# A change to a kernel

A Trainium2 kernel in raw Bass. Each change is traced through the code before it is run; then its result is given, and at the end why.

## The inputs

From the reference program:

~~~python
kernel_name = 'mk_gnn_preln_d4_gnn_r32_9dc3d6'
~~~

The reference program's inputs, by name, type and shape:

~~~text
x: float32 [3125, 128]
src: int32 [50000]
dst: int32 [50000]
edge_attr_256: float32 [50000, 256]
edge_weight: float32 [50000]
edge_weight1: float32 [50000, 1]
L0_gnn_W1: float32 [128, 128]
L0_gnn_Wt1: float32 [1, 128]
L0_gnn_a_src1: float32 [1, 8, 16]
L0_gnn_a_trg1: float32 [1, 8, 16]
L0_gnn_a_tp1: float32 [1, 8, 16]
L0_gnn_b1: float32 [128]
L0_gnn_Wskip1: float32 [128, 128]
L0_gnn_W2: float32 [128, 128]
L0_gnn_Wt2: float32 [1, 128]
L0_gnn_a_src2: float32 [1, 1, 128]
L0_gnn_a_trg2: float32 [1, 1, 128]
L0_gnn_a_tp2: float32 [1, 1, 128]
L0_gnn_b2: float32 [128]
L1_gnn_Ws: float32 [3, 128, 128]
L1_gnn_bs: float32 [3, 128]
L1_gnn_bn_gamma: float32 [512]
L1_gnn_bn_beta: float32 [512]
L1_gnn_Wout: float32 [512, 128]
L1_gnn_bout: float32 [128]
L2_gnn_W: float32 [256, 128]
L2_gnn_b: float32 [128]
L3_gnn_W_mix: float32 [128, 128]
L3_gnn_log_scale: float32 []
L3_gnn_filter_w: float32 []
L3_gnn_filter_b: float32 []
~~~

## The kernel

This version passes the check below. Parts that the changes do not touch are left out, as marked.

~~~python
import concourse.bass as bass
from concourse import mybir
from contextlib import ExitStack
dt = mybir.dt
F32, I32, BF16 = dt.float32, dt.int32, dt.bfloat16
ALU = mybir.AluOpType
ACT = mybir.ActivationFunctionType
AX = mybir.AxisListType
P = 128
N, E, F = 3125, 50000, 128
NT = -(-N // P)
NP = NT * P
LAST = N - (NT - 1) * P
G = 4
GS = G * P
U = 8
NG = -(-((E + NT * (P - 1)) // P) // (G * U)) * U
T = NG * G
TR = [(t, min(P, T - t)) for t in range(0, T, P)]
# ... lines 20 to 54 left out
    def sb(self, name, shape, d=F32):
        return self.ctx.enter_context(self.nc.sbuf_tensor(f"{self.name}_{name}", shape, d))
# ... lines 57 to 67 left out
        block = ph.block()
# ... lines 69 to 85 left out
HOLD = {"pairs": 8, "source": 6, "norm": 6}
# ... lines 87 to 89 left out
class AttrFetch:
    def __init__(self, nc, C, ph, a, kind, first):
        self.nc, self.C, self.kind, self.first = nc, C, kind, first
# ... lines 93 to 96 left out
    def gather(self, pool, k):
        n = self.first + k
        side, slot, turn = "DS"[n // NG], k % HOLD[self.kind], k // HOLD[self.kind]
# ... lines 100 to 125 left out
class Sorter:
    def __init__(self, nc, ph, C, side, ncol, rec, ntile, count, rec_dram):
        self.nc, self.C, self.ncol = nc, C, ncol
        self.rec, self.ntile, self.count, self.rec_dram = rec, ntile, count, rec_dram
        def sb(name, shape, d=F32):
            return ph.sb(name + side, shape, d)
# ... lines 132 to 148 left out
        self.p_w = [ph.ps(f"p_w{side}{q}", [P, 512]) for q in range(2)]
# ... lines 150 to 153 left out
        (self.chain, self.oh_made, self.ranked, self.taken, self.addr_ready, self.low_ready, self.counted,
         self.pad_stored, self.pads, self.rec_loaded, self.r_ready) = (ph.sem(x + side) for x in names.split())
        self.scattered = [ph.sem(f"scattered{side}{u}") for u in range(AHEAD)]
# ... lines 157 to 183 left out
    def rank(self, V, dve):
# ... lines 185 to 187 left out
        for b in range(NT):
# ... lines 189 to 191 left out
            nc.vector.tensor_tensor(self.tmp[:], self.cum[:, 0:n], self.p_w[b % 2][:, 0:n], ALU.add).then_inc(self.taken, 1)
# ... lines 193 to 209 left out
        V.stt(self.slot[:], self.slot[:], float(T), self.tmp[:], ALU.mult, ALU.add)
# ... lines 211 to 227 left out
    def prefixes(self, pe):
        nc, n = self.nc, self.ncol
        for b in range(NT):
# ... lines 231 to 233 left out
            nc.tensor.matmul(self.p_w[b % 2][:, 0:n], self.C.before16[:], self.ohb[:, b, :], start=True, stop=True)
            nc.tensor.matmul(self.p_t[b % 2][:, 0:n], self.C.ones16[:], self.ohb[:, b, :], start=True, stop=True).then_inc(self.ranked, 1)
    def count_nodes(self, pe):
        nc = self.nc
        for i in range(self.blocks):
            pe.wait_ge(self.low_ready, i + 1)
            for k in range(min(CB, self.ncol - i * CB)):
                c = i * CB + k
                last = nc.tensor.matmul(self.p_cnt[:], self.low[:, i % 2, k, :], self.ohb[:, :, c],
                                        start=(c == 0), stop=(c == self.ncol - 1))
            last.then_inc(self.counted, 1)
def sort_by_target(nc, C, a, rec, ntile, count, rec_dram):
    with Phase(nc, "sortD") as ph:
        j = Sorter(nc, ph, C, "D", CC, rec, ntile, count, rec_dram)
        keyi = ph.sb("keyi", [P, CC], I32)
        otheri = ph.sb("otheri", [P, CC], I32)
        w1f = ph.sb("w1f", [P, CC])
# ... lines 251 to 257 stand in the diff
        @block.sync
        def _(sp):
            sp.wait_ge(filled, 1)
            for to, frm in ((keyi, a["dst"]), (otheri, a["src"]), (w1f, a["edge_weight1"]), (wf, a["edge_weight"])):
                sp.dma_start(to[:, 0:EC], frm[0:EC * P].rearrange("(p c) -> p c", p=P)).then_inc(loaded, 16)
                sp.dma_start(to[0:ER, EC:EC + 1], frm[EC * P:E].unsqueeze(1)).then_inc(loaded, 16)
            j.pads_out(sp)
            sp.wait_ge(blanked, 1)
# ... lines 266 to 270 left out
            for k, (t, n) in enumerate(TR):
                sp.dma_start(C.loc["D"][t:t + n, :], loct[0:n, k, :]).then_inc(loc_stored, 16)
            sp.wait_ge(loc_stored, 16 * len(TR))
        @block.gpsimd
        def _(pool):
            nc.gpsimd.iota(C.tile_iota[:], [[1, T]], base=0, channel_multiplier=0,
# ... lines 277 to 288 left out
        def _(dve):
# ... lines 290 to 307 left out
            for k, (t, n) in enumerate(TR):
                last = nc.vector.tensor_copy(loct[0:n, k, :], p_tr[0:n, k, :])
            last.then_inc(tr_done, 1)
        @block.tensor
        def _(pe):
            j.prefixes(pe)
            j.count_nodes(pe)
            pe.wait_ge(j.rec_loaded, 16)
            for k, (t, n) in enumerate(TR):
                last = nc.tensor.transpose(p_tr[0:n, k, :], j.rec[:, t:t + n, 1], C.ident[:])
            last.then_inc(tr_ready, 1)
def sort_by_source(nc, C, rec, ntile, count, rec_dram):
    with Phase(nc, "sortS") as ph:
        j = Sorter(nc, ph, C, "S", T, rec, ntile, count, rec_dram)
        recd = C.rec["D"]
        block = ph.block()
        @block.sync
        def _(sp):
            j.pads_out(sp)
            j.records_in(sp)
            sp.wait_ge(j.rec_loaded, 16)
        @block.gpsimd
        def _(pool):
            j.scatter(pool, 1)
        @block.vector
        def _(dve):
# ... lines 334 to 343 left out
            V.link(nc.vector.tensor_copy(j.tmp[:], C.nt["D"][:]))
# ... lines 345 to 353 left out
        def _(pe):
            j.prefixes(pe)
            j.count_nodes(pe)
def list_items(nc, C, rec, key_src, key_dst, key_keep, places):
    with Phase(nc, "items") as top:
        loc_t = top.sb("loc_t", [P, 4, P], BF16)
        dl_t = top.sb("dl_t", [P, 4, P], BF16)
        dt_t = top.sb("dt_t", [P, 4, P], BF16)
# ... lines 362 to 368 stand in the diff
            loc = ph.sb("loc", [P, T])
            ntf = ph.sb("ntf", [P, T])
            real = ph.sb("real", [P, T])
            di = ph.sb("di", [P, 2, T], I32)
            p_tr = [ph.ps(f"p_tr{q}", [P, 4, P]) for q in range(4)]
            chain, prepared, turned, taken, loc_stored = (
                ph.sem(x) for x in ("chain", "prepared", "turned", "taken", "loc_stored"))
            block = ph.block()
            @block.sync
            def _(sp):
                sp.wait_ge(taken, 1)
                for k, (t, m) in enumerate(TR):
                    sp.dma_start(C.loc["S"][t:t + m, :], loct[0:m, k, :]).then_inc(loc_stored, 16)
                sp.wait_ge(loc_stored, 16 * len(TR))
            @block.vector
            def _(dve):
                V = Vector(nc, dve, chain)
                V.link(nc.vector.tensor_copy(C.index["S"], rec[:, :, 4].bitcast(I32)))
# ... lines 387 to 393 left out
                V.ts(loc[:], rec[:, :, 1], 1.0, ALU.add)
                V.link(nc.vector.tensor_copy(ntf[:], C.nt["S"][:]))
# ... lines 396 to 400 left out
                for k, (t, m) in enumerate(TR):
                    V.ts(loct[0:m, k, :], p_tr[0][0:m, k, :], -1.0, ALU.add)
# ... lines 403 to 410 left out
            def _(pe):
                pe.wait_ge(prepared, 1)
                for q, s in enumerate((loc, dlf, dtf, ntf)):
                    for k, (t, m) in enumerate(TR):
                        last = nc.tensor.transpose(p_tr[q][0:m, k, :], s[:, t:t + m], C.ident[:])
                last.then_inc(turned, 1)
        with Phase(nc, "itemsb") as ph:
# ... lines 418 to 538 left out
            def _(pe):
# ... lines 540 to 542 left out
                def pick_out(q, stands):
                    for half in range(2):
                        for m, s in enumerate(stands):
                            for k in range(4):
                                last = nc.tensor.matmul(p_q[q][:, half, :], s[:, k, :],
# ... lines 548 to 559 left out
def count_pairs(nc, C, a, key_src, key_dst, key_keep, places):
    OH, KB = 4, 8
    with Phase(nc, "pairs") as ph:
# ... lines 563 to 569 left out
        block = ph.block()
# ... lines 571 to 613 left out
        def _(dve):
            nc.vector.memset(blk[:, KB - 1], 0.0).then_inc(opened, 1)
            for g in range(NG_ITEMS):
                if g >= OH:
                    dve.wait_ge(summed[LANES // 2 - 1], g - OH + 1)
                for s, keys in enumerate((key_src, key_dst, key_keep)):
                    for q in range(LANES):
                        k = q * NG_ITEMS + g
                        last = nc.vector.tensor_scalar(oh[:, g % OH, s, q, :], C.iota16[:], keys[:, k:k + 1], None, ALU.is_equal)
                last.then_inc(matched, 1)
        @block.tensor
        def _(pe):
            pe.wait_ge(opened, 1)
            for g in range(NG_ITEMS):
                pe.wait_ge(matched, g + 1)
                for q in range(LANES):
# ... lines 630 to 635 left out
                    last = nc.tensor.matmul(at[:, P:2 * P], dst, src, start=False, stop=True)
                    if q % 2:
                        last.then_inc(summed[q // 2], 1)
# ... lines 639 to 649 left out
def behind(i, u, d):
    return (i + (u + d) // U if (u + d) // U else i), (u + d) % U
def nth(i, u, per=1):
    return i * (U * per) + (u + 1) * per
def tiles(i, u):
    return bass.ds(i * (U * G) + u * G, G)
def gather_groups(nc, pool, ring, indexed, table, rows, gathered, used):
    def issue(i, u):
        wait_apart(pool, indexed, nth(i, u))
# ... lines 659 to 663 left out
    with pool.Fori(1, NG // U) as i:
        for u in range(U):
            wait_apart(pool, used, nth(i - 1, u))
            issue(i, u)
def index_ring(nc, act, rows, ring, indexed):
    def index(i, u):
        nc.scalar.copy(ring[:, u, :], rows[:, tiles(i, u)]).then_inc(indexed, 1)
    return index
def load_key_rows(sp, loc, rowb, loaded, used):
    def issue(i, u):
        keys = loc[tiles(i, u), :].rearrange("t p -> (t p)").partition_broadcast(P)
        sp.dma_start(rowb[:, u, :], keys).then_inc(loaded[u], 16)
    for u in range(U):
        issue(0, u)
    with sp.Fori(1, NG // U) as i:
        for u in range(U):
            sp.wait_ge(used, nth(i - 1, u))
            issue(i, u)
NODE_TILE_LOADS = [0]
def node_tiles(eng, C, side, i, u):
    NODE_TILE_LOADS[0] += 1
    regs = [eng.alloc_register(f"node_tile{NODE_TILE_LOADS[0]}_{s}") for s in range(G)]
    eng.load(regs, C.nt[side][0:1, tiles(i, u)])
    return [eng.snap(r, donate=True, min_val=0, max_val=NT - 1) for r in regs]
# ... lines 688 to 690 left out
def turns(eng, step):
    for u in range(U):
        step(0, u, before=u)
    with eng.Fori(1, NG // U - 1) as i:
        for u in range(U):
            step(i, u)
    for u in range(U):
        step(NG // U - 1, u, left=U - 1 - u)
def tile_sums(nc, at, oh, rows):
    for k in range(G):
        last = nc.tensor.matmul(at(k), oh[:, k, :], rows[:, k, :], start=True, stop=True)
    return last
def sum_pass(nc, C, name, side, table, acc, squares=False, weights=None):
    W = 2 * F if squares else F
    with Phase(nc, name) as ph:
# ... lines 706 to 709 left out
        indexed, oh_ready, raw_ready, acc_done, acc_set, squared = (
            ph.sem(x) for x in ("indexed", "oh_ready", "raw_ready", "acc_done", "acc_set", "squared"))
        gathered = [ph.sem(f"gathered{u}") for u in range(U)]
        block = ph.block()
        @block.gpsimd
        def _(pool):
            gather_groups(nc, pool, ring, indexed, table, lambda u, k: g[:, u, k, 0:F], gathered, acc_done)
        @block.scalar
        def _(act):
            index = index_ring(nc, act, C.rec[side][:, :, 0].bitcast(I32), ring, indexed)
            def step(i, u, before=U, left=U):
                act.wait_ge(gathered[u], i * (16 * G) + 16 * G)
                if squares:
                    nc.scalar.activation(g[:, u, :, F:W], g[:, u, :, 0:F], ACT.Square).then_inc(squared, 1)
            for u in range(U):
                index(0, u)
            with act.Fori(0, NG // U - 1) as i:
                for u in range(U):
                    step(i, u)
                    index(i + 1, u)
            if squares:
                for u in range(U):
                    step(NG // U - 1, u)
        @block.vector
        def _(dve):
            nc.vector.memset(acc[:], 0.0).then_inc(acc_set, 1)
            def build(i, u):
                if weights is None:
                    one_hot(nc, C, side, oh[:, u], i, u).then_inc(oh_ready, 1)
                    return
                one_hot(nc, C, side, oh[:, u], i, u).then_inc(raw_ready, 1)
                dve.wait_ge(raw_ready, nth(i, u))
                w = weights[:, tiles(i, u)].unsqueeze(2).to_broadcast([P, G, P])
                nc.vector.tensor_tensor(oh[:, u], oh[:, u], w, ALU.mult).then_inc(oh_ready, 1)
            def step(i, u, before=U, left=U):
                if left:
                    build(*behind(i, u, 1))
                nt = node_tiles(dve, C, side, i, u)
                dve.wait_ge(acc_done, nth(i, u))
                for s in range(G):
                    dve.wait_ge(acc_set, nth(i, u, G) - G + 1 + s)
                    here = acc[:, bass.ds(nt[s], 1), :].squeeze(1)
                    nc.vector.tensor_tensor(here, here, ps[u][:, s, 0:W], ALU.add).then_inc(acc_set, 1)
            build(0, 0)
            turns(dve, step)
        @block.tensor
        def _(pe):
            with pe.Fori(0, NG // U) as i:
                for u in range(U):
                    pe.wait_ge(oh_ready, nth(i, u))
                    pe.wait_ge(gathered[u], i * (16 * G) + 16 * G)
                    if squares:
                        pe.wait_ge(squared, nth(i, u))
                    tile_sums(nc, lambda k: ps[u][:, k, 0:W], oh[:, u], g[:, u]).then_inc(acc_done, 1)
def gat_pass(nc, C, name, table, H, strg3, stp, acc, negm):
    W, D = F + H, F // H
    with Phase(nc, name) as ph:
        g = ph.sb("g", [P, U, G, W])
# ... lines 768 to 774 stand in the diff
        rrun = ph.sb("rrun", [P, 1])
        m1 = ph.sb("m1", [1, 1])
        nm = ph.sb("nm", [P, U])
        f = ph.sb("f", [P, U])
        ps = [ph.ps(f"ps{u % 2}", [P, G, 256]) for u in range(2)] * (U // 2)
        p_st = ph.ps("p_st", [P, 512])
        p_t = ph.ps("p_t", [P, P])
        p_m = ph.ps("p_m", [P, 1])
        names = ("indexed oht_ready oh_ready chain strg_done max_ready turned m1_ready spread negm_ready ex_ready "
                 "f_ready msg_ready acc_done acc_set")
        (indexed, oht_ready, oh_ready, chain, strg_done, max_ready, turned, m1_ready, spread, negm_ready, ex_ready,
         f_ready, msg_ready, acc_done, acc_set) = (ph.sem(x) for x in names.split())
        gathered = [ph.sem(f"gathered{u}") for u in range(U)]
        rows_loaded = [ph.sem(f"rows_loaded{u}") for u in range(U)]
        block = ph.block()
        @block.gpsimd
        def _(pool):
            gather_groups(nc, pool, ring, indexed, table, lambda u, k: g[:, u, k, :], gathered, msg_ready)
        @block.sync
        def _(sp):
            load_key_rows(sp, C.loc["D"], rowb, rows_loaded, oht_ready)
        @block.vector
        def _(dve):
# ... lines 798 to 800 left out
            nc.vector.memset(acc[:], 0.0).then_inc(acc_set, 1)
            dve.wait_ge(acc_set, 1)
            def turn_keys(i, u):
                dve.wait_ge(rows_loaded[u], i * 16 + 16)
                nc.vector.tensor_scalar(oht[:, u], rowb[:, u], C.iota_col[:], None, ALU.is_equal).then_inc(oht_ready, 1)
            def score(i, u):
                link = Chain(dve, chain, nth(i, u, LINKS) - LINKS)
                dve.wait_ge(gathered[u], i * (16 * G) + 16 * G)
                dve.wait_ge(strg_done, nth(i, u))
# ... lines 810 to 816 left out
            def greatest(i, u):
                dve.wait_ge(turned, nth(i, u))
                nc.vector.tensor_reduce(m1[:], p_t[0:1, :], AX.X, ALU.max).then_inc(m1_ready, 1)
            def take_greatest(i, u):
                dve.wait_ge(spread, nth(i, u))
                nc.vector.tensor_scalar(nm[:, u:u + 1], p_m[:], -1.0, None, ALU.mult).then_inc(negm_ready, 1)
            def add(i, u, nt, s):
                if s == 0:
                    dve.wait_ge(acc_done, nth(i, u))
                    dve.wait_ge(f_ready, nth(i, u))
                dve.wait_ge(acc_set, nth(i, u, G) - G + 1 + s)
                here = acc[:, bass.ds(nt[s], 1), :].squeeze(1)
# ... lines 829 to 832 left out
                put.then_inc(acc_set, 1)
            def match_keys(i, u):
                one_hot(nc, C, "D", oh[:, u], i, u).then_inc(oh_ready, 1)
            def step(i, u, before=U, left=U):
                dve.wait_ge(ex_ready, nth(i, u))
# ... lines 838 to 841 left out
                if before >= 1:
                    last_group = behind(i, u, -1)
                    nt = node_tiles(dve, C, "D", *last_group)
# ... lines 845 to 855 left out
                if before >= 1:
                    add(*last_group, nt, 3)
                if left >= 1:
                    take_greatest(*behind(i, u, 1))
                if left >= 2:
                    score(*behind(i, u, 2))
# ... lines 862 to 869 left out
            turns(dve, step)
            nt = node_tiles(dve, C, "D", NG // U - 1, U - 1)
            for s in range(G):
                add(NG // U - 1, U - 1, nt, s)
        @block.scalar
        def _(act):
            index = index_ring(nc, act, C.rec["D"][:, :, 0].bitcast(I32), ring, indexed)
            def step(i, u):
                act.wait_ge(negm_ready, nth(i, u))
                nc.scalar.activation(msg[:, u, :, F:W], z[:, u], ACT.Exp, bias=nm[:, u:u + 1]).then_inc(ex_ready, 1)
                nc.scalar.activation(f[:, u:u + 1], nm[:, (u - 1) % U:(u - 1) % U + 1], ACT.Exp, bias=nm[:, u:u + 1],
                                     scale=-1.0).then_inc(f_ready, 1)
                nc.scalar.copy(negm[:, bass.ds(i * U + u, 1)], nm[:, u:u + 1])
            for u in range(U):
                index(0, u)
            with act.Fori(0, NG // U - 1) as i:
                for u in range(U):
                    step(i, u)
                    index(i + 1, u)
            for u in range(U):
                step(NG // U - 1, u)
        @block.tensor
        def _(pe):
            def ahead(i, u):
                nt = node_tiles(pe, C, "D", i, u)
                pe.wait_ge(oht_ready, nth(i, u))
                for k in range(G):
                    last = nc.tensor.matmul(p_st[:, k * 3 * H:(k + 1) * 3 * H], oht[:, u, k * P:(k + 1) * P],
                                            strg3[:, bass.ds(nt[k], 1), :].squeeze(1), start=True, stop=True)
                last.then_inc(strg_done, 1)
            def turn_max(i, u):
                pe.wait_ge(max_ready, nth(i, u))
                nc.tensor.transpose(p_t[0:1, :], rrun[:], C.ident[:]).then_inc(turned, 1)
            def spread_max(i, u):
                pe.wait_ge(m1_ready, nth(i, u))
                nc.tensor.matmul(p_m[:], C.ones[0:1, :], m1[:], start=True, stop=True).then_inc(spread, 1)
            def step(i, u, before=U, left=U):
                if left >= 2:
                    ahead(*behind(i, u, 2))
                if left >= 1:
                    spread_max(*behind(i, u, 1))
                pe.wait_ge(oh_ready, nth(i, u))
                pe.wait_ge(msg_ready, nth(i, u))
                tile_sums(nc, lambda k: ps[u][:, k, 0:W], oh[:, u], msg[:, u]).then_inc(acc_done, 1)
                if left >= 2:
                    turn_max(*behind(i, u, 2))
# ... lines 916 to 918 left out
            ahead(0, 1)
            turn_max(0, 1)
            turns(pe, step)
def attention_pass(nc, C, name, side, ht, acc, run, cont):
    W = F + 1
    SCALE = float(F) ** -0.5
    with Phase(nc, name) as ph:
# ... lines 926 to 936 stand in the diff
        df = ph.sb("df", [P, U, G])
        f = ph.sb("f", [P, U, G])
        ps = [ph.ps(f"ps{u % 2}", [P, G, 256]) for u in range(2)] * (U // 2)
        p_g = [ph.ps(f"p_g{u}", [P, GS]) for u in range(2)]
        p_l = ph.ps("p_l", [P, GS])
        p_w = ph.ps("p_w", [P, G, P])
        names = ("opened chain turned gt_ready hts_ready pen_ready products m_ready f_ready e_ready "
                 "weights_turned wt_ready acc_done acc_set")
        (opened, chain, turned, gt_ready, hts_ready, pen_ready, products, m_ready, f_ready, e_ready,
         weights_turned, wt_ready, acc_done, acc_set) = (ph.sem(x) for x in names.split())
# ... lines 947 to 952 stand in the diff
            def load(i, u):
                loc = keys[tiles(i, u), :].rearrange("t p -> (t p)").partition_broadcast(P)
                sp.dma_start(rowb[:, u, :], loc).then_inc(rows_loaded[u], 16)
                rows = C.attr[side].rearrange("(n p g) f -> n p g f", p=P, g=G)[bass.ds(i * U + u, 1)].squeeze(0)
                sp.dma_start(g[:, u, :, 0:F], rows).then_inc(gathered[u], 16)
            for u in range(U):
                load(0, u)
            with sp.Fori(1, NG // U) as i:
                for u in range(U):
                    sp.wait_ge(pen_ready, nth(i - 1, u))
                    sp.wait_ge(acc_done, nth(i - 1, u))
                    load(i, u)
        @block.vector
        def _(dve):
# ... lines 967 to 971 left out
            link(nc.vector.tensor_tensor(cont[:, 1:T], C.nt[side][:, 1:T], C.nt[side][:, 0:T - 1], ALU.not_equal))
            link(nc.vector.tensor_scalar(cont[:], cont[:], -2.0 * BIG, None, ALU.mult))
            nc.vector.memset(acc[:], 0.0).then_inc(acc_set, 1)
            dve.wait_ge(acc_set, 1)
            def penalty(i, u):
                dve.wait_ge(rows_loaded[u], i * 16 + 16)
                nc.vector.tensor_scalar(pen[:, u % 2], rowb[:, u], C.iota_col[:], -4.0 * BIG, ALU.not_equal,
                                        ALU.mult).then_inc(pen_ready, 1)
            def add(i, u, nt, s):
                if s == 0:
                    dve.wait_ge(acc_done, nth(i, u))
                    dve.wait_ge(f_ready, nth(i, u))
                dve.wait_ge(acc_set, nth(i, u, G) - G + 1 + s)
# ... lines 985 to 993 stand in the diff
                wait_apart(dve, products, nth(i, u))
                for k in range(G):
                    tile = slice(k * P, (k + 1) * P)
                    most = nc.vector.tensor_tensor_reduce(out=low[:, u % 2, tile], in0=p_l[:, tile], in1=pen[:, u % 2, tile],
                                                          scale=1.0, scalar=-BIG, op0=ALU.add, op1=ALU.max,
                                                          accum_out=mt[:, k:k + 1])
                most.then_inc(chain, 1)
# ... lines 1001 to 1003 left out
                nc.vector.tensor_tensor_scan(run[:, bass.ds(t0 + 1, G)], cont[:, bass.ds(t0, G)], mt[:],
                                             run[:, bass.ds(t0, 1)], ALU.add, ALU.max).then_inc(chain, 1)
                dve.wait_ge(chain, done + 2)
                nc.vector.tensor_tensor(old[:], run[:, bass.ds(t0, G)], cont[:, bass.ds(t0, G)], ALU.add).then_inc(chain, 1)
                nc.vector.tensor_scalar(nmn[:, u], run[:, bass.ds(t0 + 1, G)], -SCALE, None, ALU.mult)
                dve.wait_ge(chain, done + 3)
                nc.vector.tensor_tensor(df[:, u], old[:], run[:, bass.ds(t0 + 1, G)], ALU.subtract).then_inc(m_ready, 1)
            def step(i, u, before=U, left=U):
                adding = before >= 3
                if adding:
                    back = behind(i, u, -3)
                    nt = node_tiles(dve, C, side, *back)
                    add(*back, nt, 0)
                if left >= 1:
                    penalty(*behind(i, u, 1))
                if adding:
                    add(*back, nt, 1)
# ... lines 1021 to 1033 stand in the diff
        @block.scalar
        def _(act):
# ... lines 1036 to 1049 stand in the diff
                    tile = slice(k * P, (k + 1) * P)
# ... lines 1051 to 1063 stand in the diff
                pe.wait_ge(gathered[u], i * 16 + 16)
                for k in range(G):
                    last = nc.tensor.transpose(p_g[u % 2][:, k * P:(k + 1) * P], g[:, u, k, 0:F], C.ident[:])
                last.then_inc(turned, 1)
            def turn_weights(i, u):
                pe.wait_ge(e_ready, nth(i, u))
                for k in range(G):
                    last = nc.tensor.transpose(p_w[:, k, :], e[:, u % 2, k * P:(k + 1) * P], C.ident[:])
                last.then_inc(weights_turned, 1)
            def multiply(i, u):
                pe.wait_ge(hts_ready, nth(i, u))
                pe.wait_ge(gt_ready, nth(i, u))
                for k in range(G):
                    tile = slice(k * P, (k + 1) * P)
                    last = nc.tensor.matmul(p_l[:, tile], hts[:, u % 2, k, :], gt[:, u % 2, tile], start=True, stop=True)
                last.then_inc(products, 1)
            def sums(i, u):
                pe.wait_ge(wt_ready, nth(i, u))
                tile_sums(nc, lambda k: ps[u][:, k, 0:W], wt[:, u % 2], g[:, u]).then_inc(acc_done, 1)
            def step(i, u, before=U, left=U):
                if before >= 1:
                    pe.wait_ge(m_ready, nth(*behind(i, u, -1)))
                multiply(i, u)
                if left >= 1:
                    turn_rows(*behind(i, u, 1))
                if before >= 2:
                    sums(*behind(i, u, -2))
                if before >= 1:
                    turn_weights(*behind(i, u, -1))
            pe.wait_ge(opened, 1)
            turn_rows(0, 0)
            turns(pe, step)
            sums(NG // U - 1, U - 2)
            turn_weights(NG // U - 1, U - 1)
            sums(NG // U - 1, U - 1)
def turn_nodes(nc, C, name, h, ht):
    with Phase(nc, name) as ph:
        p_h = [ph.ps(f"p_h{q}", [P, 512]) for q in range(2)]
        turned, taken = ph.sem("turned"), ph.sem("taken")
        block = ph.block()
        @block.tensor
        def _(pe):
            for t in range(NT):
                if t % 4 == 0 and t >= 8:
                    pe.wait_ge(taken, t // 4 - 1)
                nc.tensor.transpose(p_h[t // 4 % 2][:, t % 4 * P:(t % 4 + 1) * P], h[:, t, :], C.ident[:]).then_inc(turned, 1)
        @block.scalar
        def _(act):
            for t in range(0, NT, 4):
                n = min(4, NT - t)
                act.wait_ge(turned, t + n)
                nc.scalar.copy(ht[:, t:t + n, :], p_h[t // 4 % 2][:, 0:n * P].rearrange("p (t n) -> p t n", n=P)).then_inc(taken, 1)
def linear(nc, C, name, parts, M, finish, store=None, beside=None):
    with Phase(nc, name) as ph:
        K = len(parts)
# ... lines 1119 to 1125 left out
        block = ph.block()
        if store is not None:
            @block.sync
            def _(sp):
                rows, table = store
                with sp.Fori(0, BATCHES) as i:
                    sp.wait_ge(finished, i + 1)
                    sp.dma_start(table.rearrange("(t p) w -> p t w", p=P)[:, bass.ds(i * NB, NB), :],
                                 rows[:, bass.ds(i * NB, NB), :]).then_inc(stored, 16)
                sp.wait_ge(stored, 16 * BATCHES)
        if beside is not None:
            @block.sync
            def _(sp):
                beside(sp)
        @block.vector
        def _(dve):
            def stage(i):
                for q, (x, _) in enumerate(parts):
                    nc.vector.tensor_copy(xs[:, q], x[:, bass.ds(i * NB, NB), :]).then_inc(staged, 1)
            stage(0)
            with dve.Fori(0, BATCHES - 1) as i:
# ... lines 1147 to 1153 left out
        def _(act):
            def take(i):
                for q in range(K):
                    act.wait_ge(turned, i * K + q + 1)
                    nc.scalar.copy(xt[:, q], p_t[q % 2][:, 0:NB, :]).then_inc(xt_ready, 1)
            take(0)
            with act.Fori(1, BATCHES) as i:
                wait_apart(act, multiplied, i)
                take(i)
        @block.tensor
        def _(pe):
            def turn(i):
                for q in range(K):
# ... lines 1167 to 1169 left out
                    for k in range(NB):
                        last = nc.tensor.transpose(p_t[q % 2][:, k, :], xs[:, q, k, :], C.ident[:])
                    last.then_inc(turned, 1)
            def multiply():
                for k in range(NB):
                    for q, (_, w) in enumerate(parts):
                        last = nc.tensor.matmul(p_y[:, k, 0:M], xt[:, q, k, :], w, start=(q == 0), stop=(q == K - 1))
                last.then_inc(multiplied, 1)
# ... lines 1178 to 1241 left out
        block = ph.block()
        @block.sync
        def _(sp):
            sp.dma_start(table.rearrange("(t p) w -> p t w", p=P), rows).then_inc(stored, 16)
            sp.wait_ge(stored, 16)
def gat_layer(nc, C, name, a, W, Wt, asrc, atrg, atp, b, Wskip, H, x, h, table, last_x=None):
    D, WD = F // H, F + H
    with Phase(nc, name) as top:
# ... lines 1250 to 1257 left out
        M = 2 * F if Wskip is not None else F
        w = top.sb("w", [P, M])
        ch = top.sb("ch", [P, H])
        pen = top.sb("pen", [P, T])
# ... lines 1262 to 1266 left out
            def _(sp):
                sp.dma_start(w[:, 0:F], W).then_inc(loaded, 16)
                if Wskip is not None:
                    sp.dma_start(w[:, F:M], Wskip).then_inc(loaded, 16)
                for k, v in enumerate((Wt, asrc, atrg, atp, b)):
                    sp.dma_start(rows[:, k, :], v.partition_broadcast(P)).then_inc(loaded, 16)
            @block.vector
            def _(dve):
                V = Vector(nc, dve, chain)
                dve.wait_ge(loaded, 16 * (6 + (Wskip is not None)))
                V.tt(tmp[:], rows[:, 0, :], rows[:, 3, :], ALU.mult)
                V.sum(ch[:], tmp[:].rearrange("p (h d) -> p h d", h=H))
                V.ts(pen[:], C.rec["D"][:, :, 1], 0.0, ALU.is_lt, -BIG, ALU.mult)
                V.tt(stp[:], C.rec["D"][:, :, 2].unsqueeze(2).to_broadcast([P, T, H]),
                     ch[:].unsqueeze(1).to_broadcast([P, T, H]), ALU.mult)
                V.tt(stp[:], stp[:], pen[:].unsqueeze(2).to_broadcast([P, T, H]), ALU.add)
# ... lines 1283 to 1292 left out
            def _(dve):
                V = Vector(nc, dve, chain)
                for k, to in ((1, tab[:, :, F:WD]), (2, strg[:])):
                    V.tt(tmp[:], tab[:, :, 0:F], per_feature(rows[:, k, :]), ALU.mult)
                    V.sum(to, tmp[:].rearrange("p t (h d) -> p t h d", h=H))
                V.bf16_terms([strg3[:, :, q * H:(q + 1) * H] for q in range(3)], strg[:])
        save_table(nc, C, name + "s", tab[:], table)
        gat_pass(nc, C, name + "p", table, H, strg3, stp, acc, negm)
        with Phase(nc, name + "c") as ph:
# ... lines 1302 to 1309 left out
            def _(act):
                act.wait_ge(asked, 1)
                nc.scalar.activation(fac[:], fac[:], ACT.Exp, bias=negm[:, NG - 1:NG], scale=-1.0).then_inc(given, 1)
                act.wait_ge(asked, 2)
                nc.scalar.activation(low[:], low[:], ACT.Exp).then_inc(given, 1)
# ... lines 1315 to 1344 left out
        block = ph.block()
        @block.scalar
        def _(act):
            roots(nc, act, stat[:, 1], stat[:, 0], to_root, rooted)
        @block.vector
        def _(dve):
            normalized_relu(Vector(nc, dve, chain), dve, x, h, tmp, stat, to_root, rooted)
LOADS = 3
SUMS = 6
# ... lines 1354 to 1359 left out
EXTRAS = 8
# ... lines 1361 to 1368 left out
def target_pass(nc, C, name, hd, hterms, tau, tterms, dinv, bias, strip, extra, strip_in, next_in, extra_in):
    with Phase(nc, name) as ph:
# ... lines 1371 to 1377 left out
        block = ph.block()
        by_target, by_source = target_strips(C), source_strips(C)
        @block.sync
        def _(sp):
            for j in range(LOADS, NT):
                sp.wait_ge(summed, j - LOADS + 1)
                if j == LOADS:
                    load_extras(sp, C, extra, 1, extra_in[1])
                sp.dma_start(strip[:, j % LOADS], by_target[j]).then_inc(strip_in[j % LOADS], 16)
            for i in range(LOADS):
                sp.wait_ge(summed, NT + i - LOADS + 1)
                sp.dma_start(strip[:, (NT + i) % LOADS], by_source[i]).then_inc(next_in[i % LOADS], 16)
        @block.tensor
        def _(pe):
            pe.wait_ge(extra_in[0], 32)
            with pe.Fori(0, NE // EXTRAS) as i:
# ... lines 1394 to 1396 left out
                for b in range(2):
                    pe.wait_ge(extra_taken, i * 2 + b + 1)
                    for k in range(4):
                        for q in range(3):
                            last = nc.tensor.matmul(px[b][:, k, :], extra[:, bass.ds(i * EXTRAS + b * 4 + k, 1), :].squeeze(1),
                                                    hterms[:, bass.ds(at[b * 4 + k], 1), q, :].squeeze(1),
                                                    start=(q == 0), stop=(q == 2))
                    last.then_inc(extra_summed, 1)
            for j in range(NT):
# ... lines 1406 to 1408 left out
                for i in range(NT):
                    last = nc.tensor.matmul(ps[j % SUMS][:, 0:3 * F], strip[:, j % LOADS, i, :],
                                            hterms[:, i].rearrange("p q f -> p (q f)"), start=(i == 0), stop=(i == NT - 1))
                last.then_inc(summed, 1)
# ... lines 1413 to 1443 left out
def source_pass(nc, C, name, a, first_attr, gg, tau, tterms, ocnt, old, new, strip, extra, strip_in, extra_in, real):
    GROUPS = 3
    with Phase(nc, name) as ph:
# ... lines 1447 to 1452 left out
        block = ph.block()
# ... lines 1454 to 1459 left out
        def _(pool):
            for k in range(FETCH["source"]):
                attr.gather(pool, k)
# ... lines 1463 to 1475 left out
        def _(pe):
            pe.wait_ge(extra_in[1], 32)
            with pe.Fori(0, NE // 4) as i:
# ... lines 1479 to 1481 left out
                for b in range(2):
                    pe.wait_ge(extra_taken, i * 2 + b + 1)
                    for k in range(2):
                        for h in range(2):
                            for q in range(3):
                                last = nc.tensor.matmul(px[b][:, k, h, :], extra[:, bass.ds(i * 4 + b * 2 + k, 1), :].squeeze(1),
                                                        tterms[:, bass.ds(at[b * 2 + k], 1), 3 * h + q, :].squeeze(1),
                                                        start=(q == 0), stop=(q == 2))
                    last.then_inc(extra_summed, 1)
            for i in range(NT):
# ... lines 1492 to 1494 left out
                for j in range(NT):
                    for h in range(2):
                        last = nc.tensor.matmul(ps[i % GROUPS][:, h, 0:3 * F], held(i)[:, j, :], terms(j, h),
                                                start=(j == 0), stop=(j == NT - 1))
                last.then_inc(summed, 1)
        @block.scalar
        def _(act):
            for i in range(NT):
                act.wait_ge(asked, i + 1)
                nc.scalar.activation(gg[:, i, :], gg[:, i, :], ACT.Tanh).then_inc(given, 1)
        @block.vector
        def _(dve):
# ... lines 1507 to 1529 left out
            def step(i):
                V.tt(tau[:, i, :], tau[:, i, :], old[:, i, :], ALU.subtract)
                dve.wait_ge(given, i + 1)
                V.tt(tau[:, i, :], tau[:, i, :], gg[:, i, :], ALU.mult)
                V.tt(new[:, i, :], tau[:, i, :], old[:, i, :], ALU.add)
# ... lines 1535 to 1548 left out
def gcn_layers(nc, C, name, a, x, h):
    L = 3
    with Phase(nc, name) as top:
# ... lines 1552 to 1566 left out
            def _(act):
                roots(nc, act, deg[:, 0], dinv[:], to_root, rooted)
            @block.sync
            def _(sp):
                sp.dma_start(ws[:], a["L1_gnn_Ws"].rearrange("l k m -> k l m")).then_inc(loaded, 16)
                sp.dma_start(wout[:], a["L1_gnn_Wout"].rearrange("(l k) m -> k l m", k=P)).then_inc(loaded, 16)
                sp.dma_start(bs[:, 0:L, :], a["L1_gnn_bs"].partition_broadcast(P)).then_inc(loaded, 16)
                sp.dma_start(bs[:, L, :], a["L1_gnn_bout"].partition_broadcast(P)).then_inc(loaded, 16)
                for k, v in enumerate(("bn_gamma", "bn_beta")):
                    sp.dma_start(gb[:, k], a["L1_gnn_" + v].rearrange("(l f) -> l f", f=F).partition_broadcast(P)).then_inc(loaded, 16)
                sp.wait_ge(loaded, 96)
            @block.vector
            def _(dve):
                V = Vector(nc, dve, chain)
                nc.vector.tensor_scalar(deg[:, 0], C.cnt["D"][:], 1.0, None, ALU.add).then_inc(to_root, 1)
                dve.wait_ge(rooted, 1)
                V.inverse_root(deg[:, 0], dinv[:], deg[:, 1])
                V.ts(ocnt[:], C.cnt["S"][:], 1.0, ALU.max)
                V.link(nc.vector.reciprocal(ocnt[:], ocnt[:]))
                V.ts(real[:], C.iota_col[:], float(LAST), ALU.is_lt)
# ... lines 1587 to 1623 left out
        with Phase(nc, name + "n") as ph:
# ... lines 1625 to 1632 left out
            def _(pool):
                for k in range(FETCH["norm"]):
                    attr.gather(pool, k)
            @block.sync
            def _(sp):
                for k in range(FETCH["norm"]):
                    attr.store(sp, k)
                attr.all_stored(sp)
            @block.scalar
            def _(act):
                roots(nc, act, var[:, 0], stat[:], to_root, rooted, L + 1)
# ... lines 1644 to 1668 left out
            def _(pe):
                def column_sums(k, y):
                    for t in range(NT):
                        last = nc.tensor.matmul(p_sum[k][:, 0:F], C.ones[:], y[:, t, :], start=(t == 0), stop=(t == NT - 1))
                    last.then_inc(given, 1)
# ... lines 1674 to 1688 left out
def attention_layer(nc, C, name, a, x, h):
    with Phase(nc, name) as top:
# ... lines 1691 to 1694 left out
        ht = top.sb("ht", [P, NT, F])
# ... lines 1696 to 1698 left out
        for side in "DS":
# ... lines 1700 to 1709 left out
            def _(act):
                act.wait_ge(asked, 1)
                nc.scalar.activation(m[:], m[:], ACT.Exp, scale=float(F) ** -0.5).then_inc(given, 1)
            @block.sync
            def _(sp):
                sp.dma_start(w[:], a["L2_gnn_W"].rearrange("(l k) m -> k l m", k=P)).then_inc(loaded, 16)
                sp.dma_start(b[:], a["L2_gnn_b"].partition_broadcast(P)).then_inc(loaded, 16)
                sp.wait_ge(loaded, 32)
# ... lines 1718 to 1746 left out
def filter_layer(nc, C, name, a, x, h, table):
    with Phase(nc, name) as top:
        agg = top.sb("agg", [P, NT, F])
        wt = top.sb("wt", [P, T])
        w = top.sb("w", [P, F])
        save_table(nc, C, name + "s", h[:], table)
        with Phase(nc, name + "a") as ph:
# ... lines 1754 to 1760 left out
            def _(sp):
                for k, n in enumerate(("log_scale", "filter_w", "filter_b")):
                    sp.dma_start(sc[:, k:k + 1], a["L3_gnn_" + n].partition_broadcast(P)).then_inc(loaded, 16)
                sp.dma_start(w[:], a["L3_gnn_W_mix"]).then_inc(loaded, 16)
                sp.wait_ge(loaded, 64)
            @block.scalar
            def _(act):
                act.wait_ge(loaded, 64)
                nc.scalar.activation(sc[:, 3:4], sc[:, 0:1], ACT.Exp).then_inc(given, 1)
                act.wait_ge(asked, 1)
                nc.scalar.activation(v[:, 0], v[:, 0], ACT.Exp, scale=-1.0).then_inc(given, 1)
                act.wait_ge(asked, 2)
                nc.scalar.activation(v[:, 1], v[:, 1], ACT.Exp, scale=-1.0).then_inc(given, 1)
            @block.vector
            def _(dve):
# ... lines 1776 to 1791 left out
                V.link(nc.vector.memset(wt[:], 0.0))
                V.link(nc.vector.copy_predicated(wt[:], oki[:], v[:, 0]))
        sum_pass(nc, C, name + "d", "D", table, agg, weights=wt)
# ... lines 1795 to 1799 left out
            def _(dve):
                V = Vector(nc, dve, chain)
                V.ts(deg[:], C.cnt["D"][:], 1.0, ALU.max)
                V.link(nc.vector.reciprocal(deg[:], deg[:]))
                V.tt(agg[:], agg[:], per_node(deg[:]), ALU.mult)
                V.tt(x[:], x[:], h[:], ALU.add)
        def finish(i, y):
            at = x[:, bass.ds(i * NB, NB), :]
# ... lines 1808 to 1811 left out
def program(nc, a, out):
    ctx = ExitStack()
    with ctx:
        def sb(name, shape, d=F32):
            return ctx.enter_context(nc.sbuf_tensor(name, shape, d))
        C = Shared()
        C.iota_row = sb("iota_row", [P, P])
        C.iota_col = sb("iota_col", [P, 1])
        C.ident = sb("ident", [P, P])
        C.ones = sb("ones", [P, P])
        C.before = sb("before", [P, P])
        C.iota16 = sb("iota16", [P, P], BF16)
        C.ones16 = sb("ones16", [P, P], BF16)
        C.before16 = sb("before16", [P, P], BF16)
        C.ext_col = sb("ext_col", [1, NE], I32)
        C.ext_row = sb("ext_row", [1, NE], I32)
        PASSED[:] = [nc.alloc_semaphore("passed")]
        constants(nc, C)
        C.rec, C.nt, C.cnt, C.loc, C.index = {}, {}, {}, {}, {}
        records = {}
# ... lines 1832 to 1838 stand in the diff
        C.index["D"], C.index["S"] = C.rec["D"][:, :, 4].bitcast(I32), index_s[:]
        C.attr = {side: nc.dram_tensor(f"attr{side}", [SLOTS, F], F32).ap() for side in "DS"}
        C.pairs = nc.dram_tensor("pairs", [STRIPS * STRIP, 2 * P], F16).ap()
        with Phase(nc, "graph") as top:
            C.tile_iota = top.sb("tile_iota", [P, T])
            C.pairs_cleared = top.sem("pairs_cleared")
            sort_by_target(nc, C, a, C.rec["D"], C.nt["D"], C.cnt["D"], records["D"])
            rec_s = top.sb("recS", [P, T, RW])
            sort_by_source(nc, C, rec_s, C.nt["S"], C.cnt["S"], records["S"])
# ... lines 1848 to 1854 left out
        t136 = nc.dram_tensor("table_heads", [NP, F + 8], F32).ap()
        t129 = nc.dram_tensor("table_head", [NP, F + 1], F32).ap()
        table = nc.dram_tensor("table", [NP, F], F32).ap()
# ... lines 1858 to 1861 left out
            def _(dve):
                nc.vector.memset(x[:, NT - 1, :], 0.0).then_inc(cleared, 1)
            @block.sync
            def _(sp):
                sp.wait_ge(cleared, 1)
                whole = (NT - 1) * P
                sp.dma_start(x[:, 0:NT - 1, :], a["x"][0:whole, :].rearrange("(t p) f -> p t f", p=P)).then_inc(loaded, 16)
                sp.dma_start(x[0:LAST, NT - 1, :], a["x"][whole:N, :]).then_inc(loaded, 16)
                sp.wait_ge(loaded, 32)
# ... lines 1871 to 1889 left out
            def _(sp):
                whole = (NT - 1) * P
                sp.dma_start(out[0:whole, :].rearrange("(t p) f -> p t f", p=P), x[:, 0:NT - 1, :]).then_inc(stored, 16)
                sp.dma_start(out[whole:N, :], x[0:LAST, NT - 1, :]).then_inc(stored, 16)
                sp.wait_ge(stored, 32)
# ... lines 1895 to 1913 left out
~~~

## The check

Each version is built for the chip and then run in the instruction-level simulator with its race detector on. The run must end, and the outputs must be finite and agree with the reference within bounds. A version can fail by a data race, a semaphore race, a deadlock, NaN or inf, wrong values, a read of memory that it has not written, or a refusal by the build. The simulator fills memory that was never written with NaN and refuses most reads of bytes that still belong to an earlier tile.

## Change 1, to the kernel above

~~~diff
--- before.py
+++ after.py
@@ -251,7 +251,7 @@
         wf = ph.sb("wf", [P, CC])
         blank = ph.sb("blank", [P, NT * 2 * P], F16)
         p_tr = ph.ps("p_tr", [P, 4, P])
-        loct = ph.sb("loct", [P, len(TR), P])
+        loct = ph.sb("loct", [P, len(TR), P], BF16)
         filled, loaded, blanked, tr_ready, tr_done, loc_stored = (
             ph.sem(x) for x in ("filled", "loaded", "blanked", "tr_ready", "tr_done", "loc_stored"))
         block = ph.block()
@@ -362,7 +362,7 @@
         nt_t = top.sb("nt_t", [P, 4, P], BF16)
         jj = top.sb("jj", [P, 3, 4])
         n = top.sb("n", [P, 4])
-        loct = top.sb("loct", [P, len(TR), P])
+        loct = top.sb("loct", [P, len(TR), P], BF16)
         with Phase(nc, "itemsa") as ph:
             dtf = ph.sb("dtf", [P, T])
             dlf = ph.sb("dlf", [P, T])
@@ -768,7 +768,7 @@
         msg = ph.sb("msg", [P, U, G, W])
         oh = ph.sb("oh", [P, U, G, P])
         oht = ph.sb("oht", [P, U, GS], BF16)
-        rowb = ph.sb("rowb", [P, U, GS])
+        rowb = ph.sb("rowb", [P, U, GS], BF16)
         ring = ph.sb("ring", [P, U, G], I32)
         z = ph.sb("z", [P, U, G, H])
         rm = ph.sb("rm", [P, 1])
@@ -926,11 +926,11 @@
         g = ph.sb("g", [P, U, G, W])
         gt = ph.sb("gt", [P, 2, GS])
         hts = ph.sb("hts", [P, 2, G, P])
-        pen = ph.sb("pen", [P, 2, GS])
+        pen = ph.sb("pen", [P, 2, GS], BF16)
         low = ph.sb("low", [P, 2, GS])
         e = ph.sb("e", [P, 2, GS])
         wt = ph.sb("wt", [P, 2, G, P])
-        rowb = ph.sb("rowb", [P, U, GS])
+        rowb = ph.sb("rowb", [P, U, GS], BF16)
         mt = ph.sb("mt", [P, G])
         old = ph.sb("old", [P, G])
         nmn = ph.sb("nmn", [P, U, G])
@@ -947,6 +947,16 @@
         gathered = [ph.sem(f"gathered{u}") for u in range(U)]
         rows_loaded = [ph.sem(f"rows_loaded{u}") for u in range(U)]
         block = ph.block()
+        @block.gpsimd
+        def _(pool):
+            def take_nodes(i, u, before=U, left=U):
+                nt = node_tiles(pool, C, side, i, u)
+                if before >= 2:
+                    pool.wait_ge(products, nth(*behind(i, u, -2)))
+                for k in range(G):
+                    last = nc.gpsimd.tensor_copy(hts[:, u % 2, k, :], ht[:, bass.ds(nt[k], 1), :].squeeze(1))
+                last.then_inc(hts_ready, 1)
+            turns(pool, take_nodes)
         @block.sync
         def _(sp):
             keys = C.loc[side]
@@ -985,9 +995,6 @@
                 here = acc[:, bass.ds(nt[s], 1), :].squeeze(1)
                 nc.vector.scalar_tensor_tensor(here, here, f[:, u, s:s + 1], ps[u][:, s, 0:W], ALU.mult,
                                                ALU.add).then_inc(acc_set, 1)
-            def take_weights(i, u):
-                dve.wait_ge(weights_turned, nth(i, u))
-                nc.vector.tensor_copy(wt[:, u % 2], p_w[:]).then_inc(wt_ready, 1)
             def greatest(i, u, add_last):
                 done = nth(i, u, LINKS) - LINKS + START
                 dve.wait_ge(pen_ready, nth(i, u))
@@ -1021,13 +1028,9 @@
                 greatest(i, u, lambda: add(*back, nt, 2) if adding else None)
                 if adding:
                     add(*back, nt, 3)
-                if before >= 1:
-                    take_weights(*behind(i, u, -1))
             penalty(0, 0)
             turns(dve, step)
             for u in (U - 3, U - 2, U - 1):
-                if u == U - 1:
-                    take_weights(NG // U - 1, U - 1)
                 nt = node_tiles(dve, C, side, NG // U - 1, u)
                 for s in range(G):
                     add(NG // U - 1, u, nt, s)
@@ -1036,14 +1039,13 @@
             def take_rows(i, u):
                 act.wait_ge(turned, nth(i, u))
                 nc.scalar.copy(gt[:, u % 2], p_g[u % 2][:]).then_inc(gt_ready, 1)
-            def take_nodes(i, u):
-                nt = node_tiles(act, C, side, i, u)
-                for k in range(G):
-                    last = nc.scalar.copy(hts[:, u % 2, k, :], ht[:, bass.ds(nt[k], 1), :].squeeze(1))
-                last.then_inc(hts_ready, 1)
+            def take_weights(i, u, before=U):
+                if before >= 2:
+                    act.wait_ge(acc_done, nth(*behind(i, u, -2)))
+                act.wait_ge(weights_turned, nth(i, u))
+                nc.scalar.copy(wt[:, u % 2], p_w[:]).then_inc(wt_ready, 1)
             def step(i, u, before=U, left=U):
                 if left >= 1:
-                    take_nodes(*behind(i, u, 1))
                     take_rows(*behind(i, u, 1))
                 act.wait_ge(m_ready, nth(i, u))
                 for k in range(G):
@@ -1051,13 +1053,11 @@
                     ex = nc.scalar.activation(e[:, u % 2, tile], low[:, u % 2, tile], ACT.Exp, bias=nmn[:, u, k:k + 1], scale=SCALE)
                 ex.then_inc(e_ready, 1)
                 nc.scalar.activation(f[:, u], df[:, u], ACT.Exp, scale=SCALE).then_inc(f_ready, 1)
-            take_nodes(0, 0)
+                if before >= 1:
+                    take_weights(*behind(i, u, -1), before=before - 1)
             take_rows(0, 0)
-            with act.Fori(0, NG // U - 1) as i:
-                for u in range(U):
-                    step(i, u)
-            for u in range(U):
-                step(NG // U - 1, u, left=U - 1 - u)
+            turns(act, step)
+            take_weights(NG // U - 1, U - 1)
         @block.tensor
         def _(pe):
             def turn_rows(i, u):
@@ -1832,7 +1832,7 @@
         for s in "DS":
             C.nt[s] = sb(f"nt{s}", [P, T], I32)
             C.cnt[s] = sb(f"cnt{s}", [P, NT])
-            C.loc[s] = nc.dram_tensor(f"loc{s}", [T, P], F32).ap()
+            C.loc[s] = nc.dram_tensor(f"loc{s}", [T, P], BF16).ap()
             records[s] = nc.dram_tensor(f"records{s}", [SLOTS, RW], F32).ap()
         C.rec["D"] = sb("recD", [P, T, RW])
         index_s = sb("indexS", [P, T], I32)
~~~

### Trace

1. Hunks in order.
 - `sort_by_target`: `loct` becomes BF16, filled from `p_tr`, stored to `C.loc["D"]`.
 - `list_items`: `loct` becomes BF16, stored to `C.loc["S"]`.
 - `gat_pass`: `rowb` becomes BF16.
 - `attention_pass` buffers: `pen` and `rowb` become BF16.
 - `attention_pass` gains a gpsimd block, `take_nodes`, writing `hts`, waiting `products`, incrementing `hts_ready`.
 - DVE loses `take_weights` (wait `weights_turned`, write `wt`, increment `wt_ready`), in `step` and in the tail.
 - ScalarE loses `take_nodes`, gains `take_weights` with a wait on `acc_done`; its loop becomes `turns(act, step)` plus one tail call.
 - `program`: `C.loc` in DRAM becomes BF16.

2. Narrowed keys. Are the values exact? `loct` holds in-tile node positions compared with `C.iota_col` (0 to 127), and items with a negative value are pads (`C.rec["D"][:, :, 1], 0.0, ALU.is_lt`). Integers to 128 are exact in bf16. `p_tr` stays fp32 in PSUM and only the SBUF copy narrows, so the PSUM write-width rule is untouched. Both DMA ends, `loct` to `C.loc` and `C.loc` to `rowb`, change together, so no cast is asked of the sync queue. Other uses of `list_items`' `loct` are in lines left out; nothing is concluded there.

3. Narrowed `pen`. It holds 0 or -4·BIG. Zero is exact; a rounded -4·BIG is still far below the `scalar=-BIG` floor. `low` and `mt` stay fp32, so the running maximum is not accumulated in bf16. The operand `in0=p_l` is the only PSUM tensor input. This closes.

4. New gpsimd block. Operands `ht` and `hts` are both SBUF, so the no-PSUM rule for this engine holds. Slot `hts[:, u % 2]`: group 0 and group 1 write with no wait; group 2 waits `products` at `nth(0, 0)` = 1, after multiply(0) read slot 0. In the loop at i=1, u=0, `behind(1, 0, -2)` is (0, 6), value 7: multiply of group 6, the last reader of slot 0. In the last turn u=7 waits on group 5 of that turn. Only the fourth copy carries `hts_ready`; each core works through its own share in order, and the instruction completes when all eight cores are done, so the earlier three have landed. No copy reads another's output. Closed.

5. ScalarE `take_weights`. Write slot `wt[:, u % 2]`. Step 1 calls group 0 with before=0; step 2 calls group 1 with before=1; step 3 calls group 2 with before=2 and waits `acc_done` at 1, i.e. sums(0), the last reader of slot 0. Middle, i=1, u=0: group (0,7), waiting on (0,5), value 6. Tail: group U-1 of the last turn, default before=U, waits on U-3. `wt` is safe against PE's reads. `p_w` is one buffer: turn_weights(g) must follow take_weights(g-1). PE's step g+1 runs `sums(g-1)` first, which waits `wt_ready` for g-1. That holds too.

6. Cycle? PE step u needs `m_ready` of u-1, `hts_ready` of u (gpsimd, needing products of u-2), `gt_ready` of u (ScalarE step u-1, before its exponentials), then `wt_ready` of u-2 (ScalarE step u-1, end). ScalarE step u-1 ends with take_weights(u-2), needing turn_weights(u-2) from PE step u-1 and acc_done of u-4 from PE step u-2. All point backwards. The tail: PE runs sums(U-2), which needs wt_ready of U-2, given in ScalarE step U-1; then turn_weights(U-1), then ScalarE's tail copy, then sums(U-1). No cycle.

7. What else did the removed DVE wait and signal order? First `low[:, u % 2]`: greatest(u) overwrites what exp(u-2) reads. Formerly `weights_turned` covered it. Now greatest(u) waits `products` of u; PE issued multiply(u) after turn_weights(u-2), which waited `e_ready` of u-2. Still ordered. `e[:, u % 2]`: exp(u) follows `m_ready` of u, itself after products of u, after turn_weights(u-2); the skill's tensor engine page states that matmuls complete in program order, so e's reader is done.

8. Next `ps`. `ps = [... for u in range(2)] * (U // 2)` gives two real buffers, so sums(g) writes the bytes sums(g-2) wrote, and must follow DVE's `add(g-2, s)` for s = 0 to 3. Which wait gives that? `sums` waits only `wt_ready`. Formerly DVE's step(g+1) ran `add(*back, nt, 3)` for back = g-2, then `take_weights(g)`, which raised `wt_ready`; the signal followed all four adds. Now ScalarE raises it.

9. Trace with g=2, the first reuse. DVE step(0,3): add(0,0), penalty(4), add(0,1), greatest(3) with add(0,2) inside, ending in `...ALU.subtract).then_inc(m_ready, 1)`, and only then `add(*back, nt, 3)`, reading `ps[0][:, 3, 0:W]`. PE step(0,4): waits `m_ready` at 4, which is met before add(0,3) is issued; multiply(4); turn_rows(5); sums(2): wait `wt_ready` at 3, then writes `ps[2]`, the same buffer as `ps[0]`, all four k including k=3.

10. Can any other path carry add(0,3) to PE before that write?
 - ScalarE step(0,3): waits `turned`, `m_ready` at 4, `acc_done` at 1 and `weights_turned` at 3. `m_ready` is the only DVE signal, and it precedes add(0,3).
 - `hts_ready` at 5 comes from gpsimd, which waits `products` at 3, a PE signal.
 - `gathered[5]` for i=0 is loaded without waiting. Later turns wait `pen_ready` and `acc_done` of the previous turn, far earlier on DVE.
 - `acc_set` is waited on in the printed code only by DVE.
 The PE step is printed whole, and no other wait in it before that write carries add(0,3). Nothing orders the pair.

11. The same pair recurs at every g: add(g-2, 3) in DVE step g+1 against sums(g) in PE step g+2. The two also touch one PSUM bank: each `[P, G, 256]` fp32 buffer is 4 KiB, and k=2 and k=3 share its second bank. The skill's PSUM page says that a TensorE write beside a VectorE read in one bank and quadrant collides and that the hardware does not arbitrate. The intervening multiply and transposes on PE are only time; they supply no ordering.

12. Weighing. Steps 2 to 7 close, apart from unseen uses of `loct`. Steps 8 to 10 leave an unordered PSUM read and write, present on every schedule as a missing order, and visible to a race detector from group 2 of the first attention pass. Wrong sums would follow only if the timing were bad. The forecast is a data race on `ps`, between DVE's fourth `add` and PE's `tile_sums` two groups later.

Verdict before the run: it fails with a data race (chance of passing: 5 in 100).

### Result

The version failed with a data race.

~~~text
PsumBankConflict: PSUM bank conflict (core 0): PE WRITE(attD_ps0) and the earlier DVE READ(attD_ps0) both use PSUM bank 1, partitions 0-31, and nothing orders them: the earlier instruction is DVE instruction #9175 and engine PE is only synchronized with DVE instructions through #9174.
Prior Instruction I-45451 : DVE TensorScalarPtr out=[dt.float32@att_accD_set:R[DVE_tmp_45449][[3225, 128], [1, 129]]] in=[dt.float32@att_accD_set:R[DVE_tmp_45449][[3225, 128], [1, 129]], dt.float32@attD_f_set+3:[[32, 128], [1, 1]], dt.float32@attD_ps0_set+768:[[1024, 128], [1, 129]]] op0=AluOpType.mult reverse0=False op1=AluOpType.add reverse1=False apply_transpose=False is_tensor_scalar_addr=False is_scalar_tensor_tensor=True is_tensor_tensor_scan=False negate_second_output=False  update:S[attD_acc_set]++1
Current Instruction I-47252 :  PE Matmult out=[dt.float32@attD_ps0_set+512:[[1024, 128], [1, 129]]] in=[dt.float32@attD_g_set+1290:[[4128, 128], [1, 129]], dt.float32@attD_wt_set+256:[[1024, 128], [1, 128]]] start_tensor_calc=True stop_tensor_calc=True tile_size=(128, 128) tile_position=(0, 0) 
~~~

## Trying a fix

Steps 8 to 10 found this fault. The message's DVE read of `attD_ps0` at offset 768 is `add(g-2, 3)`; the PE write at 512 is `tile_sums` with k=2, in the same bank 1. PE is synchronized only through #9174, while the read is #9175.

~~~diff
--- before.py
+++ after.py
@@ -1078,5 +1078,7 @@
                     last = nc.tensor.matmul(p_l[:, tile], hts[:, u % 2, k, :], gt[:, u % 2, tile], start=True, stop=True)
                 last.then_inc(products, 1)
-            def sums(i, u):
+            def sums(i, u, before=U):
+                if before >= 2:
+                    pe.wait_ge(acc_set, nth(*behind(i, u, -2), G) + 1)
                 pe.wait_ge(wt_ready, nth(i, u))
                 tile_sums(nc, lambda k: ps[u][:, k, 0:W], wt[:, u % 2], g[:, u]).then_inc(acc_done, 1)
@@ -1088,5 +1090,5 @@
                     turn_rows(*behind(i, u, 1))
                 if before >= 2:
-                    sums(*behind(i, u, -2))
+                    sums(*behind(i, u, -2), before=before - 2)
                 if before >= 1:
                     turn_weights(*behind(i, u, -1))
~~~

The memset gives `acc_set` 1 and each group adds 4, so group 2 waits for 5, which `add(0, 3)` gives. The adds form a chain, so later increments are ordered after the counted ones. DVE reaches that add in step g+1, needing only `products` of g+1 and older sums, both issued before PE's `sums(g)` in step g+2: no cycle. Groups 0 and 1 skip the wait. A hidden fault in later phases, perhaps in left-out uses of the narrowed keys, remains the risk. Chance of passing: 88 in 100.

The patched version passed the check.

The run confirms that the wait cures the race in both attention passes and that no second fault appears; the patched version was not run on a chip. The forecast's "needing only `products` of g+1 and older sums" is false: `add` also waits `f_ready`, and `greatest` waits `pen_ready`. Its steps g+1 and g+2 also miss the tails. The wait also holds k=0 and k=1 back for the fourth add, whose bank they do not use; the original kernel's order did the same.

## Why change 1 failed

The deciding rule, from the message and the Trainium skill's PSUM page, is that two engines must not use one bank and quadrant unordered. In the original kernel DVE ran `take_weights` after the fourth `add` in its own queue, so `wt_ready` carried the order to PE. On a chip an overlap raises `PSUM_COLLISION` with bad data, so it can be harmed; not run there.

The trace in hindsight. The forecast before the first run was right. Steps 8 to 10 decided it: the shared `ps` buffer and `m_ready` raised before the fourth add.

Step 11 is false in "recurs at every g: add(g-2, 3) in DVE step g+1 against sums(g) in PE step g+2". Groups 0 and 1 have no g-2. For the last turn's group U-1 all four adds of U-3 run in DVE's tail, unordered with `sums(NG // U - 1, U - 1)` in the failing version; the last two sums run after PE's turns. The new wait covers these as well.

Step 9's place for add(0,2) inside `greatest` rests on left-out lines. Step 2's doubt about other uses of `loct` is settled, in the simulator, by the patched version's pass.

To carry over. When a copy that raises a semaphore moves to another engine, list what the old engine did before it in its own queue, such as reads of a reused PSUM buffer, and check that the new signal, or another wait on the engine that writes next, still puts those reads before the write.
